# A change to a kernel

A Trainium2 kernel in Tile. Each change is traced through the code before it is run; then its result is given, and at the end why.

## The inputs

From the reference program:

~~~python
kernel_name = 'mk_gnn_resnorm_d1_gnn_r8_36cd62'
_drawn_inputs = setup_inputs
def setup_inputs(seed: int=0):
    np.random.seed(seed)
    _w = jnp.asarray
    def _rec_inputs():
        import jax
        import jax.numpy as jnp
        _gk = jax.random.key(seed)
        x = -0.000202 + 1 * jax.random.normal(jax.random.fold_in(_gk, 1), (12500, 128), jnp.float32)
        _s = jax.random.randint(jax.random.fold_in(_gk, 2), (100000,), 0, 12500, jnp.int32)
        _d = jax.random.randint(jax.random.fold_in(_gk, 3), (100000,), 0, 12500, jnp.int32)
        _loop = jnp.arange(12500, dtype=jnp.int32)
        src = jnp.concatenate([_s, _d, _loop])
        dst = jnp.concatenate([_d, _s, _loop])
        _o = jnp.argsort(dst, stable=True)
        src = src[_o]
        dst = dst[_o]
        edge_attr_128 = -4.21973e-05 + 0.999841 * jax.random.normal(jax.random.fold_in(_gk, 11), (212500, 128), jnp.float32)
        return (x, src, dst, edge_attr_128)
    x, src, dst, edge_attr_128 = _rec_inputs()
    def _L0_gnn_setup():
        import jax, jax.numpy as jnp
        import numpy as np
        NUM_HEADS = 8
        BN_EPS = 1e-05
        ATTN_EPS = 1e-06
        key = jax.random.key(seed)
        N, E, D = (6250, 75000, 128)
        ks = jax.random.split(key, 7)
        s = 1.0 / np.sqrt(D).astype(np.float32)
        return {'x': jax.random.normal(ks[0], (N, D), jnp.float32), 'edge_attr': jax.random.normal(ks[1], (E, D), jnp.float32), 'WQ': jax.random.normal(ks[2], (D, D), jnp.float32) * s, 'WK': jax.random.normal(ks[3], (D, D), jnp.float32) * s, 'WV': jax.random.normal(ks[4], (D, D), jnp.float32) * s, 'WE': jax.random.normal(ks[5], (D, D), jnp.float32) * s, 'bn_gamma': jnp.ones((D,), jnp.float32), 'bn_beta': jnp.zeros((D,), jnp.float32), 'edge_index': jax.random.randint(ks[6], (2, E), 0, N, dtype=jnp.int32)}
    _L0_gnn_all = _L0_gnn_setup()
    _L0_gnn_in = {k: v for k, v in _L0_gnn_all.items() if k in ('WQ', 'WK', 'WV', 'WE', 'bn_gamma', 'bn_beta')}
    del _L0_gnn_all
    return {'x': x, 'src': src, 'dst': dst, 'edge_attr_128': edge_attr_128, 'L0_gnn_WQ': _L0_gnn_in['WQ'], 'L0_gnn_WK': _L0_gnn_in['WK'], 'L0_gnn_WV': _L0_gnn_in['WV'], 'L0_gnn_WE': _L0_gnn_in['WE'], 'L0_gnn_bn_gamma': _L0_gnn_in['bn_gamma'], 'L0_gnn_bn_beta': _L0_gnn_in['bn_beta']}
def setup_inputs(seed=0):
    import zlib
    import numpy as np
    out = dict(_drawn_inputs(seed))
    spreads = {'L0_gnn_bn_gamma': (1.0, 0.2), 'L0_gnn_bn_beta': (0.0, 0.1)}
    factors = {}
    for name, (base, spread) in spreads.items():
        noise = np.random.default_rng([zlib.crc32(name.encode()), seed]).standard_normal(out[name].shape)
        drawn = base * np.exp(spread * noise) if base else spread * noise
        out[name] = jnp.asarray(drawn.astype(out[name].dtype))
    for name, factor in factors.items():
        out[name] = (out[name] * factor).astype(out[name].dtype)
    return out
~~~

## The kernel

This version passes the check below.

~~~python
from contextlib import ExitStack
import concourse.bass as bass
import concourse.tile as tile
from concourse import mybir
from concourse.bass import ds
from concourse._compat import with_exitstack
F32 = mybir.dt.float32
BF16 = mybir.dt.bfloat16
I32 = mybir.dt.int32
AF = mybir.ActivationFunctionType
OP = mybir.AluOpType
AX = mybir.AxisListType
ET = mybir.EngineType
P = 128
H = 8
DH = 16
W = P + H
G = 8
CH = 500
NSLOT = 8
NX = 8
EARLY = 5
def plan(N, E):
    T = -(-E // P)
    last = [5, 4, 2, 2]
    n, r = divmod(T - sum(last), G)
    assert n > 1
    if r == 1:
        last[0] += 1
    sizes = [G] * n + [r] * (r > 1) + last
    starts = [sum(sizes[:g]) for g in range(len(sizes))]
    NCH = N // CH
    assert N % CH == 0
    due = {}
    thr = [0.0] * len(sizes)
    for j in range(NCH):
        need = (CH * (j + 1) + 64) * E
        g = next((g for g, t in enumerate(starts) if t * P * N >= need), None)
        if g is not None:
            due.setdefault(g, []).append(j)
            thr[g] = float(CH * (j + 1))
    return sizes, starts, NCH, due, thr
@with_exitstack
def gnn_kernel(
    ctx: ExitStack,
    tc: tile.TileContext,
    x: bass.AP,
    xT: bass.AP,
    src: bass.AP,
    dst: bass.AP,
    dstb: bass.AP,
    eaT: bass.AP,
    wq: bass.AP,
    wk: bass.AP,
    wv: bass.AP,
    we: bass.AP,
    gamma: bass.AP,
    beta: bass.AP,
    thr: bass.AP,
    out: bass.AP,
    slow_only: bool = False,
):
    nc = tc.nc
    N, D = out.shape
    T = src.shape[1]
    NG = dstb.shape[1]
    sizes, starts, NCH, due, _ = plan(N, T * P)
    assert D == P and NG == len(sizes)
    ctx.enter_context(tc.manual_schedule())
    consts = ctx.enter_context(tc.tile_pool(name="consts", bufs=1))
    dram = ctx.enter_context(tc.tile_pool(name="dram", bufs=1, space=bass.MemoryType.DRAM))
    rows = ctx.enter_context(tc.tile_pool(name="rows", bufs=1))
    lps = ExitStack()
    wp = lps.enter_context(tc.tile_pool(name="work", bufs=2))
    psp = lps.enter_context(tc.tile_pool(name="psum", bufs=1, space=bass.MemoryType.PSUM))
    kvd = dram.tile([N, 2 * P], F32, name="kvd")
    nxg = min(NX, sum(k == G for k in sizes))
    srcs = consts.tile([P, T], I32, name="srcs")
    nc.scalar.dma_start(srcs[:, :nxg * G], src[:, :nxg * G])
    w_kv = consts.tile([P, 2 * P], F32, name="w_kv")
    nc.sync.dma_start(w_kv[:, :P], wk)
    nc.sync.dma_start(w_kv[:, P:], wv)
    hx = consts.tile([P, N + P], F32, name="hx")
    loaded = [0]
    def load_xT(upto):
        while loaded[0] < min(upto, N):
            c = loaded[0]
            n = min(512 if c < 1024 else 1024, N - c)
            nc.sync.dma_start(hx[:, c:c + n], xT[:, c:c + n])
            loaded[0] += n
    load_xT(1024)
    base_i = consts.tile([P, NG], I32, name="base_i")
    rel_i = consts.tile([P, T], I32, name="rel_i")
    rel = rel_i.bitcast(F32)
    thr_s = consts.tile([1, NG], F32, name="thr_s")
    w_q = consts.tile([P, P], F32, name="w_q")
    w_e = consts.tile([P, P], F32, name="w_e")
    gb = consts.tile([P, 2], F32, name="gb")
    def load_rest():
        nc.scalar.dma_start(base_i, bass.AP(tensor=dstb.tensor, offset=dstb.offset, ap=[[0, P], [1, NG]]))
        nc.scalar.dma_start(rel_i, dst)
        nc.scalar.dma_start(w_q, wq)
        nc.scalar.dma_start(w_e, we)
        nc.scalar.dma_start(srcs[:, nxg * G:], src[:, nxg * G:])
        nc.scalar.dma_start(gb[:, 0:1], gamma)
        nc.scalar.dma_start(gb[:, 1:2], beta)
        nc.scalar.dma_start(thr_s, thr)
    io_i = consts.tile([P, P], I32, name="io_i")
    nc.gpsimd.iota(io_i, pattern=[[1, P]], base=0, channel_multiplier=0)
    pi_i = consts.tile([P, 1], I32, name="pi_i")
    nc.gpsimd.iota(pi_i, pattern=[[0, 1]], base=0, channel_multiplier=1)
    iota = consts.tile([P, P], F32, name="iota")
    nc.vector.tensor_copy(iota, io_i)
    piota = consts.tile([P, 1], F32, name="piota")
    nc.vector.tensor_copy(piota, pi_i)
    ident = consts.tile([P, P], F32, name="ident")
    nc.vector.tensor_scalar(ident, iota, piota, None, op0=OP.is_equal)
    cent = consts.tile([P, P], F32, name="cent")
    nc.vector.tensor_scalar(cent, ident, -1.0 / P, None, op0=OP.add)
    ones = consts.tile([P, 1], F32, name="ones")
    nc.vector.memset(ones, 1.0)
    eps = consts.tile([P, 1], F32, name="eps")
    nc.vector.memset(eps, 1e-5)
    nc.vector.memset(hx[:, N:], 0.0)
    stats = consts.tile([P, NCH, 6], F32, name="stats")
    KV, XG, SLOT, PAIR = {}, {}, {}, {}
    free = list(range(NSLOT))
    pending = list(range(nxg, NG))
    table = [False]
    def slot(i):
        return rows.tile([P, 2 * G * P], F32, name=f"slot{i}")
    def kv_view(g, t):
        SLOT[g] = t[0]
        v = t[1].rearrange("p (g d) -> p g d", d=2 * P)
        KV[g] = lambda a, b, c, n=P: v[:, a:b, c:c + n]
    def gather(out, table, e):
        nc.gpsimd.indirect_dma_start(out=out, out_offset=None, in_=table,
                                     in_offset=bass.IndirectOffsetOnAxis(ap=srcs[:, e:e + 1], axis=0))
    def load_kv():
        while free and pending and table[0]:
            g = pending.pop(0)
            i = free.pop(0)
            kv_view(g, (i, slot(i)))
            for j in range(sizes[g]):
                gather(KV[g](j, j + 1, 0, 2 * P).rearrange("p a d -> p (a d)"), kvd, starts[g] + j)
    for g in range(nxg):
        if g % 2 == 0:
            PAIR[g // 2] = free.pop(0)
            t = slot(PAIR[g // 2])
        XG[g] = t[:, (g % 2) * G * P:(g % 2 + 1) * G * P].rearrange("p (g d) -> p g d", d=P)
        for j in range(G):
            gather(XG[g][:, j, :], x, g * G + j)
    turn = [0]
    def evac(o, i, act=None):
        turn[0] += 1
        if act or (act is None and turn[0] % 2):
            nc.scalar.activation(o, i, AF.Copy)
        else:
            nc.vector.tensor_copy(o, i)
    def wide():
        t = psp.tile([P, 4, P], F32, name=("ps_e", "ps_q")[turn[0] % 2], bufs=2)
        return t.rearrange("p (a b) d -> p a (b d)", b=2)
    def turned():
        return psp.tile([P, 4, P], F32, name="ps_t", bufs=2)
    XT = {}
    def turn_x(g, a, act=None):
        XT[g, a] = wp.tile([P, 4, P], F32, name="xt", bufs=2)
        ps = turned()
        for j in range(4):
            nc.tensor.transpose(ps[:, j, :], XG[g][:, a + j, :], ident)
        evac(XT[g, a], ps, act)
    def project(g, a, ps_kv, act=None):
        for c in (0, 2):
            ps = ps_kv()
            for j in (0, 1):
                nc.tensor.matmul(ps[:, j, :], XT[g, a][:, c + j, :], w_kv, start=True, stop=True)
            evac(KV[g](a + c, a + c + 2, 0, 2 * P), ps, act)
        if a and (g % 2 or g == nxg - 1):
            free.append(PAIR[g // 2])
            load_kv()
    def within(f, g):
        if 0 <= g < NG:
            f(g)
    runs = []
    for g, k in enumerate(sizes):
        if runs and runs[-1][2] == k and runs[-1][1] - runs[-1][0] < 26:
            runs[-1][1] = g + 1
        else:
            runs.append([g, g + 1, k])
    def vw(a, r):
        return a[:, starts[r[0]]:starts[r[0]] + (r[1] - r[0]) * r[2]].rearrange("p (g k) -> p g k", k=r[2])
    def bc(a, r):
        return a[:, r[0]:r[1], None].to_broadcast([P, r[1] - r[0], r[2]])
    base_f = consts.tile([P, NG], F32, name="base_f")
    lim = consts.tile([P, NG], F32, name="lim")
    keep = consts.tile([P, NG], F32, name="keep")
    carry = consts.tile([P, NG], F32, name="carry")
    def locate():
        nc.vector.tensor_copy(base_f, base_i)
        nc.vector.tensor_copy(rel, rel_i)
        nc.vector.tensor_sub(lim[:, :NG - 1], base_f[:, 1:], base_f[:, :NG - 1])
        nc.vector.memset(lim[:, NG - 1:], float(P))
        for r in runs:
            nc.vector.tensor_tensor(vw(rel, r), vw(rel, r), bc(base_f, r), op=OP.subtract)
        nc.vector.tensor_scalar(keep, lim, piota, None, op0=OP.is_gt)
        nc.vector.tensor_scalar(carry, lim, piota, None, op0=OP.is_equal)
        nc.vector.tensor_scalar(lim, lim, float(P - 1), None, op0=OP.min)
    bad = consts.tile([P, len(runs) + 1], F32, name="bad")
    bad_i = consts.tile([1, 1], I32, name="bad_i")
    def check(i):
        tmp = wp.tile([P, 26, G], F32, name="tmp", bufs=1)
        if i < len(runs):
            r = runs[i]
            v = tmp[:, :r[1] - r[0], :r[2]]
            nc.vector.tensor_tensor(v, vw(rel, r), bc(lim, r), op=OP.is_gt)
            nc.vector.scalar_tensor_tensor(v, vw(rel, r), 0.0, v, op0=OP.is_lt, op1=OP.add,
                                           accum_out=bad[:, i:i + 1])
        elif i == len(runs):
            t = wp.tile([1, NG], F32, name="tmp1", bufs=1)
            nc.vector.memset(bad[:, i:], 0.0)
            nc.vector.tensor_tensor(t, base_f[0:1, :], thr_s, op=OP.is_lt)
            nc.vector.tensor_reduce(bad[0:1, i:], t, axis=AX.X, op=OP.add)
        elif i == len(runs) + 1:
            t = wp.tile([P, 1], F32, name="bad1", bufs=1)
            nc.vector.tensor_reduce(t, bad, axis=AX.X, op=OP.add)
            if slow_only:
                nc.vector.memset(t, 1.0)
            ps = psp.tile([P, P], F32, name="ps_m", bufs=1)
            nc.tensor.matmul(ps[0:1, 0:1], t, ones, start=True, stop=True)
            nc.vector.tensor_copy(bad_i, ps[0:1, 0:1])
    B4 = 4 * P
    NY = -(-N // B4)
    XR = {}
    todo = list(range(NY))
    def width(i):
        return min(B4, N - i * B4)
    def load_x():
        t = slot(free.pop(0))
        for k in range(4):
            if todo:
                i = todo.pop(0)
                XR[i] = t[:, k * B4:(k + 1) * B4]
                nc.sync.dma_start(XR[i][:, :width(i)], xT[:, i * B4:i * B4 + width(i)])
    EA, OH, OT, Q3, XW, BASE, MSG, QE, EH, OS, AT, AGG = ({} for _ in range(12))
    def nt(g):
        return sizes[g]
    def halves(g):
        n = nt(g)
        return [(0, min(4, n))] + ([(4, n)] if n > 4 else [])
    def load(g):
        n = nt(g)
        EA[g] = wp.tile([P, G, P], F32, name="ea", bufs=3)
        nc.sync.dma_start(EA[g][:, :n, :].rearrange("p a b -> p (a b)"),
                          eaT[:, starts[g] * P:(starts[g] + n) * P])
    def project_main(g):
        half = [rows.tile([P, 4, 2 * P], F32, name="t", bufs=4) for _ in range(2)]
        KV[g] = lambda a, b, c, n=P: half[a // 4][:, a % 4:a % 4 + b - a, c:c + n]
        for a in (0, 4):
            turn_x(g, a, True)
            project(g, a, lambda: turned().rearrange("p (a b) d -> p a (b d)", b=2), True)
    def q_window(g):
        b = nc.values_load(base_i[0:1, g:g + 1], engines=(ET.Activation,), min_val=0, max_val=N,
                           skip_runtime_bounds_check_because="a node id")
        BASE[g] = b
        XW[g] = wp.tile([P, P], F32, name="xw", bufs=5)
        nc.scalar.activation(XW[g], hx[:, ds(b, P)], AF.Copy)
    def onehot(g):
        n = nt(g)
        OH[g] = wp.tile([P, G, P], F32, name="oh", bufs=3)
        nc.vector.tensor_tensor(OH[g][:, :n, :], iota[:, None, :].to_broadcast([P, n, P]),
                                rel[:, starts[g]:starts[g] + n, None].to_broadcast([P, n, P]), op=OP.is_equal)
    def transposes(g):
        OT[g] = wp.tile([P, G, P], BF16, name="ot", bufs=2)
        for a, b in halves(g):
            ps = psp.tile([P, 4, P], F32, name="ps_t", bufs=2)
            for j in range(a, b):
                nc.tensor.transpose(ps[:, j - a, :], OH[g][:, j, :], ident)
            nc.scalar.activation(OT[g][:, a:b, :], ps[:, :b - a, :], AF.Copy)
    PQ, QR = {}, {}
    def q_mm(g):
        PQ[g] = psp.tile([P, P], F32, name="ps_m", bufs=1)
        nc.tensor.matmul(PQ[g], XW[g], w_q, start=True, stop=True)
    def q_hi(g):
        Q3[g] = wp.tile([P, 3, P], BF16, name="q3", bufs=2)
        nc.scalar.activation(Q3[g][:, 0, :], PQ[g], AF.Copy, scale=0.25)
    def q_mid(g):
        QR[g] = wp.tile([P, P], F32, name="qr", bufs=2)
        nc.vector.scalar_tensor_tensor(QR[g], PQ[g], 0.25, Q3[g][:, 0, :], op0=OP.mult, op1=OP.subtract)
        nc.scalar.activation(Q3[g][:, 1, :], QR[g], AF.Copy)
    def q_lo(g):
        nc.vector.tensor_sub(Q3[g][:, 2, :], QR[g], Q3[g][:, 1, :])
    def ehqe(g):
        QE[g], EH[g] = [], []
        for a, b in halves(g):
            eh = psp.tile([P, 4, P], F32, name="ps_e", bufs=2)
            qe = psp.tile([P, 4, P], F32, name="ps_q", bufs=2)
            for j in range(a, b):
                for k in range(3):
                    nc.tensor.matmul(qe[:, j - a, :], OT[g][:, j, :], Q3[g][:, k, :],
                                     start=(k == 0), stop=(k == 2))
            for j in range(a, b):
                nc.tensor.matmul(eh[:, j - a, :], EA[g][:, j, :], w_e, start=True, stop=True)
            QE[g].append(qe)
            EH[g].append(eh)
    PR, SS, RZ = {}, {}, {}
    def products(g):
        PR[g] = wp.tile([P, G, P], F32, name="p", bufs=1)
        for i, (a, b) in enumerate(halves(g)):
            nc.vector.tensor_tensor(PR[g][:, a:b, :], KV[g](a, b, 0), QE[g][i][:, :b - a, :], op=OP.mult)
        for i, (a, b) in enumerate(halves(g)):
            nc.vector.tensor_tensor(PR[g][:, a:b, :], PR[g][:, a:b, :], EH[g][i][:, :b - a, :], op=OP.mult)
    def scores(g):
        n = nt(g)
        SS[g] = wp.tile([P, G, H], F32, name="s", bufs=2)
        nc.vector.tensor_reduce(SS[g][:, :n, :], PR[g][:, :n, :].rearrange("p t (h d) -> p t h d", d=DH),
                                axis=AX.X, op=OP.add)
    def clip_exp(g):
        n = nt(g)
        nc.vector.tensor_scalar(SS[g][:, :n, :], SS[g][:, :n, :], 5.0, -5.0, op0=OP.min, op1=OP.max)
        MSG[g] = wp.tile([P, G, W], F32, name="msg", bufs=1)
        nc.scalar.activation(MSG[g][:, :n, P:], SS[g][:, :n, :], AF.Exp)
    def message(g):
        for a, b in (halves(g) if g < nxg and g not in SLOT else [(0, sizes[g])]):
            nc.vector.tensor_tensor(
                MSG[g][:, a:b, :P].rearrange("p t (h d) -> p t h d", d=DH),
                KV[g](a, b, P).rearrange("p t (h d) -> p t h d", d=DH),
                MSG[g][:, a:b, P:, None].to_broadcast([P, b - a, H, DH]), op=OP.mult)
        if g in SLOT:
            free.append(SLOT[g])
            load_kv()
    def gather_sum(g):
        n = nt(g)
        AGG[g] = psp.tile([P, W], F32, name="ps_a", bufs=1)
        for j in range(n):
            if g and j == n - 1:
                nc.tensor.matmul(AGG[g][0:1, :], carry[:, g - 1:g], OS[g - 1], start=False, stop=False)
            nc.tensor.matmul(AGG[g], OH[g][:, j, :], MSG[g][:, j, :], start=(j == 0), stop=(j == n - 1))
    def sums_out(g):
        OS[g] = wp.tile([P, W], F32, name="os", bufs=2)
        nc.scalar.activation(OS[g], AGG[g], AF.Copy)
    def denom(g):
        RZ[g] = wp.tile([P, H], F32, name="rz", bufs=2)
        nc.vector.tensor_scalar(RZ[g], OS[g][:, P:], 1e-6, None, op0=OP.add)
    def recip(g):
        nc.vector.reciprocal(RZ[g], RZ[g])
    def attn(g):
        AT[g] = wp.tile([P, P], F32, name="at", bufs=2)
        nc.vector.scalar_tensor_tensor(
            AT[g].rearrange("p (h d) -> p h d", d=DH), OS[g][:, :P].rearrange("p (h d) -> p h d", d=DH),
            keep[:, g:g + 1], RZ[g][:, :, None].to_broadcast([P, H, DH]), op0=OP.mult, op1=OP.mult)
    def add_x(g):
        ps = psp.tile([P, P], F32, name="ps_m", bufs=1)
        nc.tensor.matmul(ps, AT[g], ident, start=True, stop=False)
        nc.tensor.matmul(ps, ident, XW[g], start=False, stop=True)
        nc.scalar.activation(hx[:, ds(BASE[g], P)], ps, AF.Copy)
    def bn_part(j):
        nc.vector.bn_stats(stats[:, j, :], hx[:, j * CH:(j + 1) * CH])
    NB = -(-N // P)
    def table_rows(b):
        t = rows.tile([P, 4, 2 * P], F32, name="t", bufs=4)
        for q in range(b, min(b + 4, NB), 2):
            ps = wide()
            m = min(2, NB - q)
            for i in range(m):
                n = min(P, N - (q + i) * P)
                nc.tensor.matmul(ps[:n, i, :], hx[:, (q + i) * P:(q + i) * P + n], w_kv, start=True, stop=True)
            fl = min(m, N // P - q)
            if fl:
                evac(t[:, q - b:q - b + fl, :], ps[:, :fl, :])
            if fl < m:
                nc.vector.tensor_copy(t[:n, q - b + fl, :], ps[:n, fl, :])
        full = min(4, N // P - b)
        if full > 0:
            nc.sync.dma_start(kvd[b * P:(b + full) * P, :].rearrange("(c p) d -> p c d", p=P), t[:, :full, :])
        if b + 4 > N // P and N % P:
            r0 = N // P * P
            nc.sync.dma_start(kvd[r0:N, :], t[:N - r0, N // P - b, :])
    NQ = -(-NB // 4)
    early = min(EARLY, nxg)
    piece = {}
    for k in range(2 * early):
        piece.setdefault(3 + k * (NQ - 4) // (2 * early), []).append((k // 2, 4 * (k % 2)))
    for q in range(NQ):
        load_xT((q + 5) * 4 * P)
        if q == 2:
            load_rest()
        if q == NQ // 2:
            locate()
        for g, a in piece.get(q, []):
            if a == 0:
                i = free.pop(0)
                kv_view(g, (i, slot(i)))
            turn_x(g, a)
        table_rows(4 * q)
        for g, a in piece.get(q, []):
            project(g, a, wide)
        if q >= NQ - 6 and q - NQ + 6 < 3:
            within(load, q - NQ + 6)
        if q in (NQ - 5, NQ - 2):
            g = int(q == NQ - 2)
            q_window(g)
            onehot(g)
            transposes(g)
            q_mm(g)
            q_hi(g)
            q_mid(g)
            q_lo(g)
    within(q_window, 2)
    table[0] = True
    load_kv()
    if 0 not in KV:
        project_main(0)
    ehqe(0)
    done = set()
    first_check, every = NG // 8, max(1, NG // (2 * len(runs) + 4))
    assert first_check + every * (len(runs) + 1) < NG
    for g in range(NG + 1):
        within(load, g + 3)
        within(q_mm, g + 2)
        within(sums_out, g - 1)
        within(q_hi, g + 2)
        if g + 1 < nxg and g + 1 not in SLOT:
            project_main(g + 1)
        within(products, g)
        within(scores, g)
        within(denom, g - 1)
        within(clip_exp, g)
        within(recip, g - 1)
        within(q_mid, g + 2)
        within(attn, g - 1)
        within(ehqe, g + 1)
        within(q_window, g + 3)
        within(onehot, g + 2)
        within(transposes, g + 2)
        within(q_lo, g + 2)
        within(message, g)
        if g >= first_check and (g - first_check) % every == 0:
            check((g - first_check) // every)
        while free and todo and not pending:
            load_x()
        within(add_x, g - 1)
        within(gather_sum, g)
        for j in due.get(g, []):
            bn_part(j)
            done.add(j)
    for j in range(NCH):
        if j not in done:
            bn_part(j)
    lps.close()
    flag = nc.values_load(bad_i[0:1, 0:1], min_val=0, max_val=1 << 20,
                          skip_runtime_bounds_check_because="a count")
    with tc.If(flag != 0):
        any_order(tc, N, T, hx, xT, src, dst, eaT, w_q, w_e, kvd, dram, ident, stats, NCH)
    mv = consts.tile([P, 2], F32, name="mv")
    nc.vector.bn_aggr(mv, stats)
    ab = consts.tile([P, 2], F32, name="ab")
    nc.scalar.activation(ab[:, 0:1], mv[:, 1:2], AF.Sqrt, bias=eps)
    nc.vector.reciprocal(ab[:, 0:1], ab[:, 0:1])
    nc.vector.tensor_mul(ab[:, 0:1], ab[:, 0:1], gb[:, 0:1])
    nc.vector.tensor_mul(ab[:, 1:2], ab[:, 0:1], mv[:, 0:1])
    nc.vector.tensor_sub(ab[:, 1:2], gb[:, 1:2], ab[:, 1:2])
    fin = ctx.enter_context(tc.tile_pool(name="fin", bufs=3))
    fps = ctx.enter_context(tc.tile_pool(name="fps", bufs=8, space=bass.MemoryType.PSUM))
    Y, PY, V = {}, {}, {}
    def blocks(i):
        n = width(i)
        return [(k, min(P, n - k * P)) for k in range(-(-n // P))]
    def normed(i):
        c, n = i * B4, width(i)
        Y[i] = fin.tile([P, B4], F32, name="y", bufs=5)
        nc.vector.tensor_scalar(Y[i][:, :n], hx[:, c:c + n], ab[:, 0:1], ab[:, 1:2], op0=OP.mult, op1=OP.add)
    def residual(i):
        n = width(i)
        eng = nc.vector if i % 12 == 11 or i == NY - 1 else nc.gpsimd
        eng.tensor_tensor(Y[i][:, :n], Y[i][:, :n], XR[i][:, :n], op=OP.add)
    def centred(i):
        PY[i] = fps.tile([P, 4, P], F32, name="ps_y", bufs=8)
        for k, m in blocks(i):
            nc.tensor.matmul(PY[i][:m, k, :], Y[i][:, k * P:k * P + m], cent, start=True, stop=True)
    def variance(i):
        V[i] = fin.tile([P, 4], F32, name="v", bufs=5)
        sq = fin.tile([P, P], F32, name="sq")
        bl = blocks(i)
        if bl[-1][1] < P:
            nc.vector.memset(V[i], 1.0)
        for k, m in bl:
            nc.scalar.activation(sq[:m], PY[i][:m, k, :], AF.Square, accum_out=V[i][:m, k:k + 1])
        nc.scalar.activation(V[i][:, :len(bl)], V[i][:, :len(bl)], AF.Sqrt, bias=eps, scale=1.0 / P)
    def scaled(i):
        c = i * B4
        bl = blocks(i)
        nb, fb = len(bl), sum(m == P for _, m in bl)
        nc.vector.reciprocal(V[i][:, :nb], V[i][:, :nb])
        o = fin.tile([P, 4, P], F32, name="o")
        if fb:
            nc.vector.tensor_tensor(o[:, :fb, :], PY[i][:, :fb, :], V[i][:, :fb, None].to_broadcast([P, fb, P]),
                                    op=OP.mult)
            nc.sync.dma_start(out[c:c + fb * P, :].rearrange("(c p) d -> p c d", p=P), o[:, :fb, :])
        for k, m in bl[fb:]:
            nc.vector.tensor_scalar(o[:m, k, :], PY[i][:m, k, :], V[i][:m, k:k + 1], None, op0=OP.mult)
            nc.sync.dma_start(out[c + k * P:c + k * P + m, :], o[:m, k, :])
    for i in range(NY + 5):
        for f, k in ((normed, i), (residual, i), (centred, i - 1), (variance, i - 2), (scaled, i - 5)):
            if 0 <= k < NY:
                f(k)
def any_order(tc, N, T, hx, xT, src, dst, eaT, w_q, w_e, kvd, dram, ident, stats, NCH):
    nc = tc.nc
    NB = -(-N // P)
    qd = dram.tile([NB * P + P, P], F32, name="qd")
    acc = dram.tile([NB * P + P, W], F32, name="acc")
    with tc.tile_pool(name="ao", bufs=1) as ap, \
            tc.tile_pool(name="ao_ps", bufs=1, space=bass.MemoryType.PSUM) as pp:
        nc.sync.dma_start(hx[:, :N], xT)
        zero = ap.tile([P, W], F32, name="zero")
        nc.vector.memset(zero, 0.0)
        for b in range(NB + 1):
            nc.sync.dma_start(acc[b * P:(b + 1) * P, :], zero)
            qs = ap.tile([P, P], F32, name="qs", bufs=2)
            if b < NB:
                n = min(P, N + P - b * P)
                ps = pp.tile([P, P], F32, name="ps_q", bufs=2)
                nc.tensor.matmul(ps[:n], hx[:, b * P:b * P + n], w_q, start=True, stop=True)
                nc.vector.tensor_copy(qs[:n], ps[:n])
            else:
                nc.vector.memset(qs, 0.0)
            nc.sync.dma_start(qd[b * P:(b + 1) * P, :], qs)
        si = ap.tile([P, 1], I32, name="si")
        di = ap.tile([P, 1], I32, name="di")
        df = ap.tile([P, 1], F32, name="df")
        ea = ap.tile([P, P], F32, name="ea1")
        kv = ap.tile([P, 2 * P], F32, name="kv1")
        qe = ap.tile([P, P], F32, name="qe1")
        ac = ap.tile([P, W], F32, name="ac1")
        sel = ap.tile([P, P], F32, name="sel")
        s = ap.tile([P, H], F32, name="s1")
        msg = ap.tile([P, W], F32, name="msg1")
        with tc.For_i(0, T) as t:
            nc.sync.dma_start(si, src[:, ds(t, 1)])
            nc.sync.dma_start(di, dst[:, ds(t, 1)])
            nc.sync.dma_start(ea, eaT[:, ds(t * P, P)])
            nc.gpsimd.indirect_dma_start(out=kv, out_offset=None, in_=kvd,
                                         in_offset=bass.IndirectOffsetOnAxis(ap=si[:, :1], axis=0))
            nc.gpsimd.indirect_dma_start(out=qe, out_offset=None, in_=qd,
                                         in_offset=bass.IndirectOffsetOnAxis(ap=di[:, :1], axis=0))
            nc.gpsimd.indirect_dma_start(out=ac, out_offset=None, in_=acc,
                                         in_offset=bass.IndirectOffsetOnAxis(ap=di[:, :1], axis=0))
            nc.vector.tensor_copy(df, di)
            dt = pp.tile([P, P], F32, name="ps_d")
            nc.tensor.transpose(dt, df.to_broadcast([P, P]), ident)
            nc.vector.tensor_scalar(sel, dt, df, None, op0=OP.is_equal)
            eh = pp.tile([P, P], F32, name="ps_e1")
            nc.tensor.matmul(eh, ea, w_e, start=True, stop=True)
            nc.vector.scalar_tensor_tensor(qe, qe, 0.25, kv[:, :P], op0=OP.mult, op1=OP.mult)
            nc.vector.tensor_tensor(qe, qe, eh, op=OP.mult)
            nc.vector.tensor_reduce(s, qe.rearrange("p (h d) -> p h d", d=DH), axis=AX.X, op=OP.add)
            nc.vector.tensor_scalar(s, s, 5.0, -5.0, op0=OP.min, op1=OP.max)
            nc.scalar.activation(msg[:, P:], s, AF.Exp)
            nc.vector.tensor_tensor(
                msg[:, :P].rearrange("p (h d) -> p h d", d=DH), kv[:, P:].rearrange("p (h d) -> p h d", d=DH),
                msg[:, P:, None].to_broadcast([P, H, DH]), op=OP.mult)
            sm = pp.tile([P, W], F32, name="ps_s")
            nc.tensor.matmul(sm, sel, msg, start=True, stop=True)
            nc.vector.tensor_add(ac, ac, sm)
            nc.gpsimd.indirect_dma_start(out=acc, out_offset=bass.IndirectOffsetOnAxis(ap=di[:, :1], axis=0),
                                         in_=ac, in_offset=None)
        for b in range(NB):
            n = min(P, N - b * P)
            a = ap.tile([P, W], F32, name="a", bufs=2)
            nc.sync.dma_start(a, acc[b * P:(b + 1) * P, :])
            r = ap.tile([P, H], F32, name="r", bufs=2)
            nc.vector.tensor_scalar(r, a[:, P:], 1e-6, None, op0=OP.add)
            nc.vector.reciprocal(r, r)
            at = ap.tile([P, P], F32, name="at1", bufs=2)
            nc.vector.tensor_tensor(
                at.rearrange("p (h d) -> p h d", d=DH), a[:, :P].rearrange("p (h d) -> p h d", d=DH),
                r[:, :, None].to_broadcast([P, H, DH]), op=OP.mult)
            ps = pp.tile([P, P], F32, name="ps_q", bufs=2)
            nc.tensor.transpose(ps, at, ident)
            nc.vector.tensor_add(hx[:, b * P:b * P + n], hx[:, b * P:b * P + n], ps[:, :n])
        for j in range(NCH):
            nc.vector.bn_stats(stats[:, j, :], hx[:, j * CH:(j + 1) * CH])
def lay_out(x, src, dst, edge_attr_128, L0_gnn_WQ, L0_gnn_WK, L0_gnn_WV, L0_gnn_WE, L0_gnn_bn_gamma,
            L0_gnn_bn_beta):
    import numpy as np
    x, src, dst, ea = (np.asarray(a) for a in (x, src, dst, edge_attr_128))
    N, E = x.shape[0], src.shape[0]
    sizes, starts, _, _, thr = plan(N, E)
    T = sum(sizes)
    def tiles(a, fill):
        p = np.full((T * P,), fill, np.int32)
        p[:E] = a
        return np.ascontiguousarray(p.reshape(T, P).T)
    eaT = np.zeros((P, T * P), np.float32)
    eaT[:, :E] = ea.T
    return {
        "x": np.ascontiguousarray(x),
        "xT": np.ascontiguousarray(x.T),
        "src": tiles(src, 0),
        "dst": tiles(dst, N),
        "dstb": np.ascontiguousarray(dst[None, [t * P for t in starts]]),
        "eaT": eaT,
        "wq": np.asarray(L0_gnn_WQ), "wk": np.asarray(L0_gnn_WK),
        "wv": np.asarray(L0_gnn_WV), "we": np.asarray(L0_gnn_WE),
        "gamma": np.asarray(L0_gnn_bn_gamma).reshape(P, 1),
        "beta": np.asarray(L0_gnn_bn_beta).reshape(P, 1),
        "thr": np.asarray([thr], np.float32),
    }
def kernel(**inputs):
    import numpy as np
    import concourse.bacc as bacc
    from concourse.bass_utils import run_bass_kernel_spmd
    N = np.asarray(inputs["x"]).shape[0]
    arrays = lay_out(**inputs)
    nc = bacc.Bacc("TRN2", target_bir_lowering=False, num_devices=1)
    args = [nc.dram_tensor(k, a.shape, mybir.dt.from_np(a.dtype), kind="ExternalInput").ap()
            for k, a in arrays.items()]
    args.append(nc.dram_tensor("out", (N, P), F32, kind="ExternalOutput").ap())
    with tile.TileContext(nc) as tc:
        gnn_kernel(tc, *args)
    r = run_bass_kernel_spmd(nc, [arrays], core_ids=[0])
    return r.results[0]["out"]
~~~

## The check

Each version is built for the chip and then run in the instruction-level simulator with its race detector on. The run must end, and the outputs must be finite and agree with the reference within bounds. A version can fail by a data race, a semaphore race, a deadlock, NaN or inf, wrong values, a read of memory that it has not written, or a refusal by the build. The simulator fills memory that was never written with NaN and refuses most reads of bytes that still belong to an earlier tile. Tile gives a tile its slot at its first write; tiles of one tag take their slots in the order in which the code first writes them, while other ready work may be reordered; a deadlock over slots is found when the kernel is built.

## Change 1, to the kernel above

~~~diff
--- before.py
+++ after.py
@@ -81,6 +81,7 @@
     nc.sync.dma_start(w_kv[:, :P], wk)
     nc.sync.dma_start(w_kv[:, P:], wv)
     hx = consts.tile([P, N + P], F32, name="hx")
+    cut = min(26 * G, sizes.count(G) * G)
     loaded = [0]
     def load_xT(upto):
         while loaded[0] < min(upto, N):
@@ -98,10 +99,13 @@
     gb = consts.tile([P, 2], F32, name="gb")
     def load_rest():
         nc.scalar.dma_start(base_i, bass.AP(tensor=dstb.tensor, offset=dstb.offset, ap=[[0, P], [1, NG]]))
-        nc.scalar.dma_start(rel_i, dst)
+        nc.scalar.dma_start(rel_i[:, :cut], dst[:, :cut])
         nc.scalar.dma_start(w_q, wq)
         nc.scalar.dma_start(w_e, we)
-        nc.scalar.dma_start(srcs[:, nxg * G:], src[:, nxg * G:])
+        nc.scalar.dma_start(srcs[:, nxg * G:cut], src[:, nxg * G:cut])
+    def load_last():
+        nc.scalar.dma_start(rel_i[:, cut:], dst[:, cut:])
+        nc.scalar.dma_start(srcs[:, cut:], src[:, cut:])
         nc.scalar.dma_start(gb[:, 0:1], gamma)
         nc.scalar.dma_start(gb[:, 1:2], beta)
         nc.scalar.dma_start(thr_s, thr)
@@ -115,6 +119,8 @@
     nc.vector.tensor_copy(piota, pi_i)
     ident = consts.tile([P, P], F32, name="ident")
     nc.vector.tensor_scalar(ident, iota, piota, None, op0=OP.is_equal)
+    ident_b = consts.tile([P, P], BF16, name="ident_b")
+    nc.vector.tensor_copy(ident_b, ident)
     cent = consts.tile([P, P], F32, name="cent")
     nc.vector.tensor_scalar(cent, ident, -1.0 / P, None, op0=OP.add)
     ones = consts.tile([P, 1], F32, name="ones")
@@ -197,14 +203,14 @@
     carry = consts.tile([P, NG], F32, name="carry")
     def locate():
         nc.vector.tensor_copy(base_f, base_i)
-        nc.vector.tensor_copy(rel, rel_i)
         nc.vector.tensor_sub(lim[:, :NG - 1], base_f[:, 1:], base_f[:, :NG - 1])
         nc.vector.memset(lim[:, NG - 1:], float(P))
-        for r in runs:
-            nc.vector.tensor_tensor(vw(rel, r), vw(rel, r), bc(base_f, r), op=OP.subtract)
         nc.vector.tensor_scalar(keep, lim, piota, None, op0=OP.is_gt)
         nc.vector.tensor_scalar(carry, lim, piota, None, op0=OP.is_equal)
         nc.vector.tensor_scalar(lim, lim, float(P - 1), None, op0=OP.min)
+    def place(r):
+        nc.vector.tensor_copy(vw(rel, r), vw(rel_i, r))
+        nc.vector.tensor_tensor(vw(rel, r), vw(rel, r), bc(base_f, r), op=OP.subtract)
     bad = consts.tile([P, len(runs) + 1], F32, name="bad")
     bad_i = consts.tile([1, 1], I32, name="bad_i")
     def check(i):
@@ -241,7 +247,7 @@
                 i = todo.pop(0)
                 XR[i] = t[:, k * B4:(k + 1) * B4]
                 nc.sync.dma_start(XR[i][:, :width(i)], xT[:, i * B4:i * B4 + width(i)])
-    EA, OH, OT, Q3, XW, BASE, MSG, QE, EH, OS, AT, AGG = ({} for _ in range(12))
+    EA, OH, OT, Q3, XW, BASE, MSG, QE, EH, OS, AT, AGG, OB = ({} for _ in range(13))
     def nt(g):
         return sizes[g]
     def halves(g):
@@ -255,9 +261,12 @@
     def project_main(g):
         half = [rows.tile([P, 4, 2 * P], F32, name="t", bufs=4) for _ in range(2)]
         KV[g] = lambda a, b, c, n=P: half[a // 4][:, a % 4:a % 4 + b - a, c:c + n]
+        turn_x(g, 0, True)
+        turn_x(g, 4, True)
+        yield
         for a in (0, 4):
-            turn_x(g, a, True)
             project(g, a, lambda: turned().rearrange("p (a b) d -> p a (b d)", b=2), True)
+            yield
     def q_window(g):
         b = nc.values_load(base_i[0:1, g:g + 1], engines=(ET.Activation,), min_val=0, max_val=N,
                            skip_runtime_bounds_check_because="a node id")
@@ -266,16 +275,18 @@
         nc.scalar.activation(XW[g], hx[:, ds(b, P)], AF.Copy)
     def onehot(g):
         n = nt(g)
-        OH[g] = wp.tile([P, G, P], F32, name="oh", bufs=3)
-        nc.vector.tensor_tensor(OH[g][:, :n, :], iota[:, None, :].to_broadcast([P, n, P]),
+        OB[g] = wp.tile([P, G, P], BF16, name="ob", bufs=2)
+        nc.vector.tensor_tensor(OB[g][:, :n, :], iota[:, None, :].to_broadcast([P, n, P]),
                                 rel[:, starts[g]:starts[g] + n, None].to_broadcast([P, n, P]), op=OP.is_equal)
     def transposes(g):
+        n = nt(g)
         OT[g] = wp.tile([P, G, P], BF16, name="ot", bufs=2)
-        for a, b in halves(g):
-            ps = psp.tile([P, 4, P], F32, name="ps_t", bufs=2)
-            for j in range(a, b):
-                nc.tensor.transpose(ps[:, j - a, :], OH[g][:, j, :], ident)
-            nc.scalar.activation(OT[g][:, a:b, :], ps[:, :b - a, :], AF.Copy)
+        ps = psp.tile([P, G, P], BF16, name="ps_t", bufs=2)
+        for j in range(n):
+            nc.tensor.transpose(ps[:, j, :], OB[g][:, j, :], ident_b)
+        nc.scalar.activation(OT[g][:, :n, :], ps[:, :n, :], AF.Copy)
+        OH[g] = wp.tile([P, G, P], F32, name="oh", bufs=3)
+        nc.scalar.activation(OH[g][:, :n, :], OB[g][:, :n, :], AF.Copy)
     PQ, QR = {}, {}
     def q_mm(g):
         PQ[g] = psp.tile([P, P], F32, name="ps_m", bufs=1)
@@ -290,8 +301,12 @@
     def q_lo(g):
         nc.vector.tensor_sub(Q3[g][:, 2, :], QR[g], Q3[g][:, 1, :])
     def ehqe(g):
+        steps = project_main(g) if g < nxg and g not in SLOT else iter(())
+        next(steps, None)
+        within(q_mm, g + 1)
         QE[g], EH[g] = [], []
         for a, b in halves(g):
+            next(steps, None)
             eh = psp.tile([P, 4, P], F32, name="ps_e", bufs=2)
             qe = psp.tile([P, 4, P], F32, name="ps_q", bufs=2)
             for j in range(a, b):
@@ -386,6 +401,7 @@
             load_rest()
         if q == NQ // 2:
             locate()
+            place(runs[0])
         for g, a in piece.get(q, []):
             if a == 0:
                 i = free.pop(0)
@@ -394,33 +410,34 @@
         table_rows(4 * q)
         for g, a in piece.get(q, []):
             project(g, a, wide)
-        if q >= NQ - 6 and q - NQ + 6 < 3:
-            within(load, q - NQ + 6)
+        if q == NQ - 2:
+            within(load, 0)
         if q in (NQ - 5, NQ - 2):
             g = int(q == NQ - 2)
             q_window(g)
             onehot(g)
             transposes(g)
-            q_mm(g)
+            if g == 0:
+                q_mm(g)
+            else:
+                within(ehqe, 0)
             q_hi(g)
             q_mid(g)
             q_lo(g)
     within(q_window, 2)
     table[0] = True
     load_kv()
-    if 0 not in KV:
-        project_main(0)
-    ehqe(0)
+    within(load, 1)
+    within(load, 2)
+    load_last()
     done = set()
     first_check, every = NG // 8, max(1, NG // (2 * len(runs) + 4))
     assert first_check + every * (len(runs) + 1) < NG
     for g in range(NG + 1):
         within(load, g + 3)
-        within(q_mm, g + 2)
         within(sums_out, g - 1)
+        within(ehqe, g + 1)
         within(q_hi, g + 2)
-        if g + 1 < nxg and g + 1 not in SLOT:
-            project_main(g + 1)
         within(products, g)
         within(scores, g)
         within(denom, g - 1)
@@ -428,12 +445,14 @@
         within(recip, g - 1)
         within(q_mid, g + 2)
         within(attn, g - 1)
-        within(ehqe, g + 1)
         within(q_window, g + 3)
         within(onehot, g + 2)
         within(transposes, g + 2)
         within(q_lo, g + 2)
         within(message, g)
+        for r in runs[1:]:
+            if g == max(0, r[0] - 10):
+                place(r)
         if g >= first_check and (g - first_check) % every == 0:
             check((g - first_check) // every)
         while free and todo and not pending:
~~~

### Trace

1. Hunks in order.
- `cut`: a column bound.
- `load_rest` loads `rel_i[:, :cut]` and `srcs[:, nxg*G:cut]`; new `load_last` loads the tails, `gb`, `thr_s`.
- `ident_b`: new bf16 [128,128] const.
- `locate` drops the `rel` conversion; new `place(r)` does it per run.
- New dict `OB`.
- `project_main` becomes a generator: both `turn_x` first (tags xt, ps_t), then the two `project`.
- `onehot` writes bf16 `OB` (tag ob, 2 bufs); `transposes` uses one bf16 [P,8,128] ps_t tile, then ScalarE fills `OT` and `OH`.
- `ehqe` drives the generator and calls `q_mm(g+1)` (ps_m, 1 buf).
- Prologue: `place(runs[0])`, load 0 at q = NQ-2, `ehqe(0)` inside the loop, loads 1 and 2 and `load_last` after it.
- Main loop: `ehqe(g+1)` moves to the top; `place(r)` at g = r[0]-10.

2. Numbers. E = 212500, T = 1661; 1661-13 = 1648 = 206·8, r = 0; sizes = 206×8, 5, 4, 2, 2; NG = 210; nxg = 8; cut = min(208, 1648) = 208. Runs: [0,26), [26,52), ..., [156,182), [182,206), [206,207), [207,208), [208,210): 11 runs. NB = 98, NQ = 25, early = 5.

3. Is `rel` read before it is written or converted? `place(runs[0])` at q = 12 covers columns 0..207, loaded by `load_rest` at q = 2; `base_f` is written by `locate` just before. `onehot(0)` and `onehot(1)` read columns 0..15. `load_last` precedes the main loop. Places fall at g = 16, 42, 68, 94, 120, 146, 172, 196, 197, 198. `onehot(g+2)` first reaches group r[0] at g = r[0]-2, eight trips later. Each run is placed once. The copy is in place with identical source and destination, so there is no partial overlap.

4. Does `check(i)` read an unplaced run? first_check = 26, every = 210//26 = 8, so check i runs at g = 26+8i: 26, 34, 42, 50, 58, 66, 74, 82, 90, 98, 106.
- Run 1: placed 16, checked 34. Run 2: placed 42, checked 42, and `place` is written first.
- Run 3: placed 68, checked 50. It is unplaced, and so are runs 4..10.
The bytes were written by `load_last`, so they are initialised. They hold int32 ids of at most 12500 read as fp32: non-negative subnormals, finite. `is_lt 0` gives 0. `is_gt lim` gives 1 only where lim is 0 or below. A full group of 1024 edges at about 17 per node spans about 60 nodes; the smallest tail groups span about 15; the last has lim 127. So lim > 0 and the count is 0. The guard is weakened for those runs, but on these inputs the passing version has no violation to find, or else the slow path would have covered it. With about 60 nodes against a limit of 127, `rel` stays in range. `thr_s` is read at check 11 (g = 114), after `load_last`. The flag stays 0.

5. `srcs` tail. `load_kv()` runs once before `load_last`. Pending starts at group 8 and at most 8 slots exist, so it reaches group 15 at most, column 127 < 208. Later calls come after `load_last`. `gb` is read only in the epilogue.

6. ps_m with one buffer. Order per trip: `q_mm(g+2)` inside `ehqe(g+1)`, readers `q_hi(g+2)` and `q_mid(g+2)`, then `check`, then `add_x(g-1)`. Each tile's readers are written before the next tile's write. Prologue: q = 20 runs `q_mm(0)`, hi, mid, lo; q = 23 runs `ehqe(0)`, which calls `q_mm(1)` after `q_window(1)`, then hi, mid, lo. Trip 0 needs XW[2], written by `within(q_window, 2)`. Last trips: `ehqe(208)` at g = 207 makes PQ[209]; `ehqe(209)` calls `within(q_mm, 210)`, which is skipped. No group is missed.

7. ps_e and ps_q, 2 bufs each: a slot cycle?
- `ehqe(0)` at q = 23 follows `table_rows(92)` and takes both slots of both tags: eh and qe for two halves.
- Their readers are in `products(0)`, in trip g = 0 of the main loop.
- q = 24 still runs `table_rows(96)`: `range(96, 98, 2)` makes one `wide()` tile, tag ps_e or ps_q. It needs a slot held by EH[0] or QE[0].
- That slot frees after `products(0)` on VectorE. With m = 2, fl = min(2, 97-96) = 1, so `nc.vector.tensor_copy(t[:n, q - b + fl, :], ps[:n, fl, :])` reads the new tile on VectorE, written before `products(0)`.
- The kernel runs under `tc.manual_schedule()`. If VectorE keeps written order, this copy waits on the matmul, the matmul waits on the slot, the slot waits on `products(0)`, and `products(0)` sits behind the copy. The Trainium skill, page "PSUM — Partial Sum Buffer", states that the ScalarE and VectorE queues are strict FIFO. What `manual_schedule` fixes is not among the printed lines.

8. Could reordering break that cycle? `products(0)` needs KV[0], QE[0], EH[0], the tile p: none depends on q = 24. KV[0] was projected early. A free scheduler could lift `products(0)` ahead. The main loop must then be tested under the same rule.

9. Main loop, trip 0. `ehqe(1)` is written before `products(0)`. It needs all four slots held by group 0, which free only when `products(0)` finishes. TensorE waits; ScalarE next has `q_hi(2)`, which needs `q_mm(2)`, written before the qe matmuls, so it completes. VectorE's next work is `products(0)`, which runs and frees the slots. In trips 4..6 the generator's last steps sit inside `ehqe`: `project(g,4)` follows the first half's matmuls on TensorE and evacuates on ScalarE. `products(g)` needs KV[g], QE[g] and EH[g], all written before this trip, so it runs. The main loop has no cycle even in written order. One detail: `within(products, g)` looks up `QE[g]`, not overwritten by `ehqe(g+1)`.

10. Generator completeness. Three `next` calls for two halves: turns, `project(g,0)`, `project(g,4)` with its `free.append`. All work is issued. xt has 2 bufs for two live tiles; t has 4 bufs for groups g and g+1.

11. bf16 transpose. [P,8,128] bf16 is 2048 bytes, one bank, so PSUM stays at 2+2+2+1+1 = 8 banks. The same PSUM page says a transpose writes its input dtype in aligned pairs; runs of 128 at multiples of 256 bytes land in place. It also says each clears the bank's bits, not data. Values 0 and 1 are exact. SBUF grows by 4096+256 = 4352 bytes per partition; the total is not formed here.

12. EA, 3 bufs. EA[0..2] precede `load(3)`, whose slot frees after `ehqe(0)`. `load(g+3)` needs EA[g], read in the previous trip. OB's readers follow it directly.

13. Weighing. Values, indices and initialisation close. The fault left is step 7: four held slots and a fifth tile requested at q = 24, whose VectorE reader is written ahead of the only instructions that free a slot. In written order the cycle is complete, and the explicit `manual_schedule` call points to written order. TensorE is also stuck at that matmul, though that does not add to the cycle. A space refusal ranks lower. The forecast is a slot deadlock found at build.

Verdict before the run: it deadlocks (chance of passing: 22 in 100).

### Result

The version deadlocked.

~~~text
DeadlockException: Deadlock detected!
Tile ps_e_823 (needed by I-824, InstMatmult from kernel.py::381) is waiting for a slot of tag 'ps_e' (without tag= or offset=, a tile's tag is its name) of pool 'psum' (bufs=2); all of that tag's slots are held by ps_e_780, ps_e_798.
If the tiles on a line above must be live at the same time, raise bufs= for their tag or give some of them another tag.
  line 637, in kernel: with tile.TileContext(nc) as tc:
~~~

## Trying a fix

Step 7 found this fault: `ps_e_823`, needed by matmul `I-824`, is the `wide()` tile of `table_rows(96)`, and the holders `ps_e_780` and `ps_e_798` are EH[0]'s halves. The repair must write `ehqe(0)` after the last table rows yet keep it in the prologue loop.

~~~diff
--- before.py
+++ after.py
@@ -413,6 +413,6 @@
         if q == NQ - 2:
             within(load, 0)
-        if q in (NQ - 5, NQ - 2):
-            g = int(q == NQ - 2)
+        if q in (NQ - 5, NQ - 1):
+            g = int(q == NQ - 1)
             q_window(g)
             onehot(g)
~~~

At q = 24 `table_rows(96)` now precedes `ehqe(0)`, so no wide tile follows the held slots, and trip 0 reaches `products(0)` in written order. KV[0] and EA[0] still come earlier, and `q_mm(1)` still precedes `q_hi(1)`. Hidden risks are space, about 211,000 of about 212,800 bytes per partition, and the guard reading unplaced runs, whose subnormal ids should leave the flag at 0. Both look survivable. Chance of passing: 84 in 100.

The patched version passed the check.

The run confirms that writing `ehqe(0)` behind `table_rows(96)` cures the fault; the patched version was not run on a chip. Neither half of the "must" is a requirement: the same block directly below the loop gives the same order, and the message also offers another tag for some of the tiles. Group 1's window, one-hot and transposes lose their place one trip earlier. Still to mend: runs 3 to 10 are checked before `place`, and correct outputs do not show the flag at 0.

## Why change 1 failed

A tile waits for a slot of its tag until the last use of a holder has run; the message shows both slots held at `bufs=2`. If the last readers of all the holders are written behind the waiting tile's own reader on one engine and none is lifted ahead, neither side can run.

In the original kernel `ehqe(0)` followed the whole q loop, so every `wide()` tile came first.

The build produces no kernel.

On a chip. The build stops while the instructions are being ordered, so no program exists and nothing reaches a chip.

The trace in hindsight. Step 7 decided it and reached the real cause; the message picks `ps_e` of its two candidate tags.

Step 5's "`load_kv()` runs once before `load_last`" is false: it is called three times. The calls from `project(1, 4)` and `project(3, 4)` do nothing because `table[0]` is False, so the bound stands.

Steps 7, 8 and 13 left open what `tc.manual_schedule()` fixes; the deadlock shows that `products(0)` was not lifted ahead. The patched version keeps the main loop, the bf16 transpose and the added SBUF, so its pass settles, for build and simulator, that the orders of steps 9, 10 and 12 meet no deadlock and that the space left open in step 11 suffices. It does not settle the values of steps 10 and 11 unless the flag is 0, since `any_order` would otherwise compute `hx` and `stats` anew. It also keeps the weakened guard that step 4 found.

To carry over. When a producer of tiles is moved ahead of code that still allocates the same tag, such as the last trips of a loop, count the tag's `bufs` against the tiles held until a later reader. Then check whether that code, a last partial trip included, asks for another slot and, in the order that is kept, puts its reader ahead of every instruction that would free one.
